# Four graph attention and mixing layers over 64 graphs

A Trainium2 kernel in raw Bass, and a series of changes to it. Each change is traced through the code, then its result is given.

The kernel runs 32 rounds of two graphs each, `UNITS = 2`, with one round loop per engine and a separate set of SBUF and PSUM buffers for each unit. Sync loads `x_in` and `adj_in` and stores `x_out`; the tensor engine does fp32 transposes, and projections in split half precision; the scalar engine makes high parts and exponentials; the vector engine makes low parts, masks, softmax steps and norms; the GpSimd engine raises variances to a power. Every hand-over inside the rounds goes through a `Signal`, a pair of semaphores whose method `at` gives the count after step k of round i and whose method `before` gives the count that all earlier rounds leave. Waits on `before` guard buffers that the next round reuses, such as `x_in`, `adj` and `x_out`. Each PSUM tensor covers whole banks, and semaphore waits pass each bank from engine to engine.

## The inputs

The reference program's inputs, by name, type and shape:

~~~text
x: float32 [64, 128, 384]
adj: float32 [64, 128, 128]
L0_gnn_Wq: float32 [384, 384]
L0_gnn_bq: float32 [384]
L0_gnn_Wk: float32 [384, 384]
L0_gnn_bk: float32 [384]
L0_gnn_Wv: float32 [384, 384]
L0_gnn_bv: float32 [384]
L0_gnn_beta: float32 []
L1_gnn_W_left: float32 [2, 384, 384]
L1_gnn_W_right: float32 [2, 384, 384]
L1_gnn_W_lin: float32 [2, 384, 384]
L1_gnn_b_lin: float32 [2, 384]
L1_gnn_ln_a: float32 [2, 384]
L1_gnn_ln_b: float32 [2, 384]
L2_gnn_Wl: float32 [2, 384, 384]
L2_gnn_bl: float32 [2, 384]
L2_gnn_Ws: float32 [2, 384, 384]
L2_gnn_bs: float32 [2, 384]
L2_gnn_Wr: float32 [2, 384, 384]
L2_gnn_br: float32 [2, 384]
L2_gnn_ln_w: float32 [2, 384]
L2_gnn_ln_b: float32 [2, 384]
L3_gnn_Wq: float32 [384, 384]
L3_gnn_Wk: float32 [384, 384]
L3_gnn_Wv: float32 [384, 384]
L3_gnn_bv: float32 [384]
L3_gnn_Wo: float32 [384, 384]
L3_gnn_bo: float32 [384]
~~~

## The kernel

This version passes the check below.

~~~python
import numpy as np
import concourse.bass as bass
from concourse import mybir
from contextlib import ExitStack
F32, F16 = mybir.dt.float32, mybir.dt.float16
ACT = mybir.ActivationFunctionType
ALU = mybir.AluOpType
AX = mybir.AxisListType
B, N, D = 64, 128, 384
H, HD = 12, 32
DT = D // 128
HG = 128 // HD
HS = HD + 1
UNITS = 2
ROUNDS = B // UNITS
WSCALE = 64.0
MASKED = -9000000000000000.0
TEMPER = float(np.sqrt(D))
BANK = 512
L0_Q, L0_K, L0_V = 0, 1, 2
L1_W = ((3, 4, 5), (6, 7, 8))
L2_W = ((9, 10, 11), (12, 13, 14))
L3_Q, L3_K, L3_V, L3_O = 15, 16, 17, 18
NW = 19
BIAS_OF = {L0_Q: 0, L0_K: 1, L0_V: 2, 5: 3, 8: 4, 9: 5, 10: 6, 11: 7, 12: 8, 13: 9, 14: 10, L3_V: 11, L3_O: 12}
NB = 13
NR = 8
class Signal:
    def __init__(self, ctx, nc, name, per_round=1, step=1):
        self.sems = [ctx.enter_context(nc.semaphore(f"{name}_{u}")) for u in range(UNITS)]
        self.per_round, self.step = per_round, step
    def __getitem__(self, u):
        return self.sems[u]
    def at(self, u, i, k=0):
        return self.sems[u], i * (self.per_round * self.step) + (k + 1) * self.step
    def before(self, u, i, k=None):
        return self.sems[u], i * (self.per_round * self.step)
def graph_layers(nc, x_d, adj_d, w_d, bias_d, rows_d, beta_d, out_d):
    ctx = ExitStack()
    with ctx:
        def sb(name, shape, dt=F32):
            return ctx.enter_context(nc.sbuf_tensor(name, shape, dt))
        def per_unit(name, shape, dt=F32):
            return [sb(f"{name}_{u}", shape, dt) for u in range(UNITS)]
        def sem(name):
            return ctx.enter_context(nc.semaphore(name))
        def signal(name, per_round=1, step=1):
            return Signal(ctx, nc, name, per_round, step)
        w_hi = sb("w_hi", [128, NW, DT, D], F16)
        w_lo = sb("w_lo", [128, NW, DT, D], F16)
        w_stage = sb("w_stage", [128, 2, DT, D])
        bias_rows = sb("bias_rows", [128, NB, D], F16)
        ones = sb("ones", [128, 128], F16)
        rows = sb("rows", [128, NR, D])
        ident = sb("ident", [128, 128])
        tri = sb("tri", [128, 3, 128])
        tri_temper = sb("tri_temper", [128, 2, 128])
        beta = sb("beta", [128, 1])
        powers = sb("powers", [128, 2])
        x_in = per_unit("x_in", [128, D])
        adj_in = per_unit("adj_in", [128, N])
        adj = per_unit("adj", [128, N])
        adj_t = per_unit("adj_t", [128, N])
        mask_bias = per_unit("mask_bias", [128, N])
        mask_pair = per_unit("mask_pair", [128, 2, N])
        x = per_unit("x", [128, D])
        z = per_unit("z", [128, D])
        x_out = per_unit("x_out", [128, D])
        t_hi = per_unit("t_hi", [128, DT, N], F16)
        t_lo = per_unit("t_lo", [128, DT, N], F16)
        a_hi = per_unit("a_hi", [128, DT, N], F16)
        a_lo = per_unit("a_lo", [128, DT, N], F16)
        b_hi = per_unit("b_hi", [128, DT, N], F16)
        b_lo = per_unit("b_lo", [128, DT, N], F16)
        v_hi = per_unit("v_hi", [128, H, HS], F16)
        v_lo = per_unit("v_lo", [128, H, HS], F16)
        p_hi = per_unit("p_hi", [128, 2, DT, N], F16)
        p_lo = per_unit("p_lo", [128, 2, DT, N], F16)
        top = per_unit("top", [128, HG, DT])
        low = per_unit("low", [128, HG, DT])
        inv = per_unit("inv", [128, H])
        flag = per_unit("flag", [128, HG, DT])
        u_pair = per_unit("u_pair", [128, 2, N])
        e = per_unit("e", [128, N])
        delta = per_unit("delta", [128, N])
        small = per_unit("small", [128, 12])
        VAR, ROOT, DENOM, INV, INV2, BASE, GAIN, TOP, UBIAS, ZSUM, DSUM, TICK = range(12)
        def col(u, c):
            return small[u][:, c:c + 1]
        sizes = {"score": 2 * DT * N, "proj": 3 * (D + 1), "delta3": 3 * N, "zc": D}
        shared = sb("shared", [128, UNITS * sum(sizes.values())])
        def share(name):
            at = UNITS * sum(v for k, v in sizes.items() if list(sizes).index(k) < list(sizes).index(name))
            return [shared[:, at + u * sizes[name]:at + (u + 1) * sizes[name]] for u in range(UNITS)]
        score = [a.rearrange("p (g t n) -> p g t n", g=2, t=DT) for a in share("score")]
        proj = [a.rearrange("p (m d) -> p m d", m=3) for a in share("proj")]
        delta3 = [a.rearrange("p (m n) -> p m n", m=3) for a in share("delta3")]
        zc = share("zc")
        bias_stage = shared[:, 0:NB * D].rearrange("p (b d) -> p b d", d=D)
        st6 = per_unit("st6", [128, 6])
        mv = per_unit("mv", [128, 2])
        b0 = [ctx.enter_context(nc.psum_tensor(f"b0_{u}", [128, BANK], F32)) for u in range(UNITS)]
        b1 = [ctx.enter_context(nc.psum_tensor(f"b1_{u}", [128, BANK], F32)) for u in range(UNITS)]
        s = [ctx.enter_context(nc.psum_tensor(f"s_{u}", [128, 2, BANK], F32)) for u in range(UNITS)]
        w_loaded = [sem("w_loaded_even"), sem("w_loaded_odd")]
        w_hi_made, w_lo_made = sem("w_hi_made"), sem("w_lo_made")
        small_loaded = sem("small_loaded")
        consts_cleared, consts_made = sem("consts_cleared"), sem("consts_made")
        dve_consts = sem("dve_consts")
        bias_hi_made, bias_made = sem("bias_hi_made"), sem("bias_made")
        bias_high_row = sem("bias_high_row")
        x_loaded = signal("x_loaded", step=16)
        adj_loaded = signal("adj_loaded", step=16)
        stored = signal("stored", step=16)
        adjt_done = signal("adjt_done")
        turned = signal("turned", 7)
        projected = signal("projected", NW)
        scored = signal("scored", 4)
        p_turned = signal("p_turned", 4)
        attended = signal("attended", 2)
        u_done = signal("u_done", 4)
        delta_turned = signal("delta_turned", 2)
        mixed = signal("mixed", 4)
        adj_copied = signal("adj_copied")
        t_hi_done = signal("t_hi_done", 7)
        proj_hi_done = signal("proj_hi_done", 16)
        exp_done = signal("exp_done", 4)
        p_hi_done = signal("p_hi_done", 4)
        e_done = signal("e_done", 4)
        masks_done = signal("masks_done", 5)
        t_lo_done = signal("t_lo_done", 7)
        proj_lo_done = signal("proj_lo_done", 12)
        biased = signal("biased", 4)
        topped = signal("topped", 4)
        lowed = signal("lowed", 2)
        lessened = signal("lessened", 4)
        p_lo_done = signal("p_lo_done", 4)
        inverted = signal("inverted", 2)
        pad_step = signal("pad_step", 4)
        o_ready = signal("o_ready", 2)
        x_in_used = signal("x_in_used")
        residual_added = signal("residual_added", 3)
        u_masked = signal("u_masked", 2)
        u_ready = signal("u_ready", 2)
        u_topped = signal("u_topped", 2)
        u_bias_ready = signal("u_bias_ready", 2)
        delta_done = signal("delta_done", 4)
        delta3_done = signal("delta3_done", 2)
        denom_done = signal("denom_done", 4)
        denom_inverted = signal("denom_inverted", 4)
        inverse_squared = signal("inverse_squared", 4)
        stats_done = signal("stats_done", 8)
        moments_done = signal("moments_done", 8)
        variance_done = signal("variance_done", 8)
        centered = signal("centered", 4)
        gain_base = signal("gain_base", 2)
        gain_done = signal("gain_done", 4)
        inner_done = signal("inner_done", 4)
        normed = signal("normed", 4)
        root_done = signal("root_done", 8)
        ORDER = [L0_Q, L0_K, L0_V, *L1_W[0], *L1_W[1], *L2_W[0], *L2_W[1], L3_Q, L3_K, L3_V, L3_O]
        HI = {w: k for k, w in enumerate([L0_Q, L0_K, L0_V, *L1_W[0], *L1_W[1], L2_W[0][0], L2_W[0][2],
                                          L2_W[1][0], L2_W[1][2], L3_Q, L3_K, L3_V])}
        LO = {w: k for k, w in enumerate([L0_Q, L0_K, L0_V, *L1_W[0][:2], *L1_W[1][:2], L2_W[0][1], L2_W[1][1],
                                          L3_Q, L3_K, L3_V])}
        ROOTS = [1, 0, 0, 1, 1, 1, 1, 1]
        INNER_NORM = {0: 1, 1: 2, 2: 4, 3: 5}
        OUTER_NORM = {0: 0, 1: 3, 2: 6, 3: 7}
        block = ctx.enter_context(nc.Block())
        @block.sync
        def _(sp):
            def load_weight(w, slot):
                sp.dma_start(w_stage[:, slot, :, :], w_d[w].rearrange("(t p) o -> p t o", p=128)).then_inc(w_loaded[slot], 16)
            sp.dma_start(beta[:, :], beta_d.partition_broadcast(128)).then_inc(small_loaded, 16)
            sp.dma_start(rows[:, :, :], rows_d.rearrange("r d -> (r d)").partition_broadcast(128)
                         .rearrange("p (r d) -> p r d", d=D)).then_inc(small_loaded, 16)
            for row in (0, 32):
                sp.dma_start(bias_stage[row:row + 1, :, :], bias_d.rearrange("(a b) d -> a b d", a=1))\
                  .then_inc(small_loaded, 16)
            load_weight(0, 0)
            load_weight(1, 1)
            with sp.Fori(1, NW // 2) as g:
                for slot in range(2):
                    sp.wait_ge(w_lo_made, g * 2 + slot - 1)
                    load_weight(g * 2 + slot, slot)
            sp.wait_ge(w_lo_made, NW - 2)
            load_weight(NW - 1, 0)
            def load(i, u):
                sp.dma_start(x_in[u][:, :], x_d[i * UNITS + u]).then_inc(x_loaded[u], 16)
                sp.dma_start(adj_in[u][:, :], adj_d[i * UNITS + u]).then_inc(adj_loaded[u], 16)
            with sp.Fori(0, ROUNDS) as i:
                for u in range(UNITS):
                    sp.wait_ge(*adj_copied.before(u, i))
                    sp.wait_ge(*x_in_used.before(u, i))
                    load(i, u)
                for u in range(UNITS):
                    sp.wait_ge(*normed.at(u, i, 3))
                    sp.dma_start(out_d[i * UNITS + u], x_out[u][:, :]).then_inc(stored[u], 16)
            for u in range(UNITS):
                sp.wait_ge(stored[u], 16 * ROUNDS)
        @block.gpsimd
        def _(pool):
            pool.memset(ident[:, :], 0.0).then_inc(consts_cleared, 1)
            pool.memset(tri[:, :, :], 1.0).then_inc(consts_cleared, 1)
            pool.memset(tri_temper[:, :, :], 1.0 / TEMPER).then_inc(consts_cleared, 1)
            pool.memset(bias_rows[:, :, :], 0.0).then_inc(consts_cleared, 1)
            pool.wait_ge(consts_cleared, 4)
            pool.affine_select(out=ident[:, :], in_=ident[:, :], compare_op=ALU.not_equal, fill=1.0, base=0,
                               pattern=[[-1, 128]], channel_multiplier=1).then_inc(consts_made, 1)
            for m, op, sign in ((0, ALU.is_gt, 1), (1, ALU.is_equal, 1), (2, ALU.is_gt, -1)):
                pool.affine_select(out=tri[:, m, :], in_=tri[:, m, :], compare_op=op, fill=0.0, base=0,
                                   pattern=[[-sign, 128]], channel_multiplier=sign).then_inc(consts_made, 1)
            for m, op, sign in ((0, ALU.is_ge, 1), (1, ALU.is_gt, -1)):
                pool.affine_select(out=tri_temper[:, m, :], in_=tri_temper[:, m, :], compare_op=op, fill=0.0, base=0,
                                   pattern=[[-sign, 128]], channel_multiplier=sign).then_inc(consts_made, 1)
            pool.wait_ge(dve_consts, 2)
            with pool.Fori(0, ROUNDS) as i:
                for k, power in enumerate(ROOTS):
                    for u in range(UNITS):
                        pool.wait_ge(*variance_done.at(u, i, k))
                        pool.tensor_tensor(col(u, ROOT), col(u, VAR), powers[:, power:power + 1], ALU.pow)\
                            .then_inc(root_done[u], 1)
        @block.scalar
        def _(act):
            act.wait_ge(small_loaded, 64)
            act.wait_ge(consts_cleared, 4)
            for row in (0, 32):
                act.activation(bias_rows[row:row + 1, :, :], bias_stage[row:row + 1, :, :], ACT.Copy, scale=WSCALE)\
                   .then_inc(bias_hi_made, 1)
            def weight_high(w, slot):
                act.activation(w_hi[:, bass.ds(w, 1), :, :].rearrange("p a t o -> p (a t o)"),
                               w_stage[:, slot, :, :].rearrange("p t o -> p (t o)"), ACT.Copy, scale=WSCALE)\
                   .then_inc(w_hi_made, 1)
            with act.Fori(0, NW // 2) as g:
                for slot in range(2):
                    act.wait_ge(w_loaded[slot], g * 16 + 16)
                    weight_high(g * 2 + slot, slot)
            act.wait_ge(w_loaded[0], 16 * (NW // 2) + 16)
            weight_high(NW - 1, 0)
            def turn_high(i, u, k):
                act.wait_ge(*turned.at(u, i, k))
                act.activation(t_hi[u][:, :, :], b0[u][:, 0:D].rearrange("p (t n) -> p t n", n=N),
                               ACT.Relu if k in (2, 4) else ACT.Copy).then_inc(t_hi_done[u], 1)
            def high(i, u, w, dst, src, scale):
                act.wait_ge(*projected.at(u, i, ORDER.index(w)))
                act.activation(dst, src, ACT.Copy, scale=scale / WSCALE).then_inc(proj_hi_done[u], 1)
            def qkv(i, u, ws, scale):
                high(i, u, ws[0], a_hi[u][:, :, :], b1[u][:, 0:D].rearrange("p (t n) -> p t n", n=N), scale)
                high(i, u, ws[1], b_hi[u][:, :, :], b0[u][:, 0:D].rearrange("p (t n) -> p t n", n=N), 1.0)
                high(i, u, ws[2], v_hi[u][:, :, 0:HD], s[u][:, 0, 0:D].rearrange("p (h n) -> p h n", n=HD), 1.0)
            def exps(i, u, k):
                act.wait_ge(*lessened.at(u, i, k))
                act.activation(score[u][:, :, :, :], score[u][:, :, :, :], ACT.Exp).then_inc(exp_done[u], 1)
            def p_high(i, u, half):
                act.wait_ge(*p_turned.at(u, i, half))
                act.activation(p_hi[u][:, :, :, :], s[u][:, :, 0:D].rearrange("p g (t n) -> p g t n", n=N),
                               ACT.Copy).then_inc(p_hi_done[u], 1)
            with act.Fori(0, ROUNDS) as i:
                for u in range(UNITS):
                    act.wait_ge(*adj_loaded.at(u, i))
                    act.wait_ge(*biased.before(u, i))
                    act.activation(adj[u][:, :], adj_in[u][:, :], ACT.Copy).then_inc(adj_copied[u], 1)
                    turn_high(i, u, 0)
                for u in range(UNITS):
                    qkv(i, u, (L0_Q, L0_K, L0_V), HD ** -0.5)
                for half in range(2):
                    for u in range(UNITS):
                        exps(i, u, half)
                    for u in range(UNITS):
                        p_high(i, u, half)
                for layer in range(2):
                    left, right, lin = L1_W[layer]
                    for u in range(UNITS):
                        turn_high(i, u, 1 + layer)
                    for u in range(UNITS):
                        high(i, u, left, a_hi[u][:, :, :], b1[u][:, 0:D].rearrange("p (t n) -> p t n", n=N), 1.0)
                        high(i, u, right, b_hi[u][:, :, :], b0[u][:, 0:D].rearrange("p (t n) -> p t n", n=N), 1.0)
                        high(i, u, lin, proj[u][:, 0, 0:D], s[u][:, 0, 0:D], 1.0)
                    for u in range(UNITS):
                        act.wait_ge(*u_ready.at(u, i, layer))
                        act.activation(e[u][:, :], e[u][:, :], ACT.Exp).then_inc(e_done[u], 1)
                for layer in range(2):
                    upper, diag, lower = L2_W[layer]
                    for u in range(UNITS):
                        turn_high(i, u, 3 + layer)
                    for u in range(UNITS):
                        act.wait_ge(*u_bias_ready.at(u, i, layer))
                        act.activation(e[u][:, :], b1[u][:, 0:N], ACT.Exp, bias=col(u, UBIAS), scale=1.0 / TEMPER,
                                       accum_out=col(u, ZSUM)).then_inc(e_done[u], 1)
                    for u in range(UNITS):
                        high(i, u, upper, proj[u][:, 0, 0:D], s[u][:, 0, 0:D], 1.0)
                        high(i, u, lower, proj[u][:, 2, 0:D], b0[u][:, 0:D], 1.0)
                for u in range(UNITS):
                    turn_high(i, u, 5)
                for u in range(UNITS):
                    qkv(i, u, (L3_Q, L3_K, L3_V), D ** -0.5)
                for half in range(2):
                    for u in range(UNITS):
                        exps(i, u, 2 + half)
                    for u in range(UNITS):
                        p_high(i, u, 2 + half)
                for u in range(UNITS):
                    turn_high(i, u, 6)
        @block.tensor
        def _(pe):
            def turn(i, u, k, src):
                for t in range(DT):
                    last = pe.transpose(b0[u][:, t * N:(t + 1) * N], src[u][:, t * 128:(t + 1) * 128], ident[:, :])
                last.then_inc(turned[u], 1)
            def project_across(i, u, w, out):
                for t in range(DT):
                    o = out[:, t * N:(t + 1) * N]
                    cols = slice(t * 128, (t + 1) * 128)
                    for k in range(DT):
                        pe.matmul(o, lhsT=w_hi[:, w, k, cols], rhs=t_hi[u][:, k, :], start=(k == 0), stop=False)
                        pe.matmul(o, lhsT=w_hi[:, w, k, cols], rhs=t_lo[u][:, k, :], start=False, stop=False)
                        last = pe.matmul(o, lhsT=w_lo[:, w, k, cols], rhs=t_hi[u][:, k, :], start=False,
                                         stop=(k == DT - 1 and w not in BIAS_OF))
                    if w in BIAS_OF:
                        last = pe.matmul(o, lhsT=bias_rows[:, BIAS_OF[w], cols], rhs=ones[:, :], start=False, stop=True)
                last.then_inc(projected[u], 1)
            def project(i, u, w, out):
                for k in range(DT):
                    pe.matmul(out, lhsT=t_hi[u][:, k, :], rhs=w_hi[:, w, k, :], start=(k == 0), stop=False)
                    pe.matmul(out, lhsT=t_hi[u][:, k, :], rhs=w_lo[:, w, k, :], start=False, stop=False)
                    pe.matmul(out, lhsT=t_lo[u][:, k, :], rhs=w_hi[:, w, k, :], start=False, stop=False)
                pe.matmul(out, lhsT=ones[:, :], rhs=bias_rows[:, BIAS_OF[w], :], start=False, stop=True)\
                  .then_inc(projected[u], 1)
            def product(out, ahi, alo, bhi, blo):
                for k in range(DT):
                    pe.matmul(out, lhsT=ahi[:, k, :], rhs=bhi[:, k, :], start=(k == 0), stop=False)
                    pe.matmul(out, lhsT=ahi[:, k, :], rhs=blo[:, k, :], start=False, stop=False)
                    last = pe.matmul(out, lhsT=alo[:, k, :], rhs=bhi[:, k, :], start=False, stop=(k == DT - 1))
                return last
            def qkv(i, u, ws):
                project_across(i, u, ws[0], b1[u])
                project_across(i, u, ws[1], b0[u])
                project(i, u, ws[2], s[u][:, 0, 0:D])
            def scores(i, u, half):
                for t in range(DT):
                    for qp, kp, n in ((a_hi, b_hi, 0), (a_hi, b_lo, 1), (a_lo, b_hi, 2)):
                        for g2 in range(2):
                            r = slice(HD * (2 * half + g2), HD * (2 * half + g2) + HD)
                            last = pe.matmul(s[u][:, g2, t * N:(t + 1) * N], lhsT=qp[u][r, t, :], rhs=kp[u][r, t, :],
                                             start=(n == 0), stop=(n == 2))
                last.then_inc(scored[u], 1)
            def turn_p(i, u, k):
                pe.wait_ge(*exp_done.at(u, i, k))
                for g2 in range(2):
                    for t in range(DT):
                        last = pe.transpose(s[u][:, g2, t * N:(t + 1) * N], score[u][:, g2, t, :], ident[:, :])
                last.then_inc(p_turned[u], 1)
            def attend(i, u, k):
                pe.wait_ge(*p_lo_done.at(u, i, k))
                for g2 in range(2):
                    for t in range(DT):
                        h = HG * t + 2 * (k % 2) + g2
                        o = b1[u][:, h * HS:(h + 1) * HS]
                        pe.matmul(o, lhsT=p_hi[u][:, g2, t, :], rhs=v_hi[u][:, h, :], start=True, stop=False)
                        pe.matmul(o, lhsT=p_hi[u][:, g2, t, :], rhs=v_lo[u][:, h, :], start=False, stop=False)
                        last = pe.matmul(o, lhsT=p_lo[u][:, g2, t, :], rhs=v_hi[u][:, h, :], start=False, stop=True)
                if k % 2:
                    last.then_inc(attended[u], 1)
            def attention(i, which, ws):
                for u in range(UNITS):
                    pe.wait_ge(*t_lo_done.at(u, i, 0 if which == 0 else 5))
                    if which == 0:
                        pe.wait_ge(*residual_added.before(u, i))
                    qkv(i, u, ws)
                for half in range(2):
                    for u in range(UNITS):
                        if half == 0:
                            pe.wait_ge(*proj_lo_done.at(u, i, LO[ws[2]]))
                        scores(i, u, half)
                    for u in range(UNITS):
                        turn_p(i, u, 2 * which + half)
                    for u in range(UNITS):
                        attend(i, u, 2 * which + half)
            pe.wait_ge(w_lo_made, NW)
            pe.wait_ge(bias_made, 1)
            pe.wait_ge(consts_made, 6)
            pe.wait_ge(dve_consts, 9)
            with pe.Fori(0, ROUNDS) as i:
                for u in range(UNITS):
                    pe.wait_ge(*x_loaded.at(u, i))
                    turn(i, u, 0, x_in)
                    pe.wait_ge(*adj_copied.at(u, i))
                    pe.transpose(s[u][:, 1, 0:N], adj[u][:, :], ident[:, :]).then_inc(adjt_done[u], 1)
                attention(i, 0, (L0_Q, L0_K, L0_V))
                for layer in range(2):
                    left, right, lin = L1_W[layer]
                    for u in range(UNITS):
                        pe.wait_ge(*(normed if layer == 0 else inner_done).at(u, i, 0))
                        turn(i, u, 1 + layer, x if layer == 0 else z)
                    for u in range(UNITS):
                        pe.wait_ge(*t_lo_done.at(u, i, 1 + layer))
                        project_across(i, u, left, b1[u])
                        project_across(i, u, right, b0[u])
                        project(i, u, lin, s[u][:, 0, 0:D])
                    for u in range(UNITS):
                        pe.wait_ge(*proj_lo_done.at(u, i, LO[right]))
                        product(s[u][:, 1, 0:N], a_hi[u], a_lo[u], t_hi[u], t_lo[u])
                        product(s[u][:, 1, N:2 * N], b_hi[u], b_lo[u], t_hi[u], t_lo[u]).then_inc(u_done[u], 1)
                    for u in range(UNITS):
                        pe.wait_ge(*proj_hi_done.at(u, i, HI[lin]))
                        pe.wait_ge(*delta_done.at(u, i, layer))
                        pe.matmul(b1[u][:, 0:D + 1], lhsT=delta[u][:, :], rhs=proj[u][:, 0, :], start=True, stop=True)\
                          .then_inc(mixed[u], 1)
                for layer in range(2):
                    upper, diag, lower = L2_W[layer]
                    for u in range(UNITS):
                        pe.wait_ge(*(normed.at(u, i, 1) if layer == 0 else inner_done.at(u, i, 2)))
                        turn(i, u, 3 + layer, x if layer == 0 else z)
                    for u in range(UNITS):
                        pe.wait_ge(*t_lo_done.at(u, i, 3 + layer))
                        product(b1[u][:, 0:N], t_hi[u], t_lo[u], t_hi[u], t_lo[u]).then_inc(u_done[u], 1)
                        project(i, u, upper, s[u][:, 0, 0:D])
                        project(i, u, diag, s[u][:, 1, 0:D])
                        project(i, u, lower, b0[u][:, 0:D])
                    for u in range(UNITS):
                        pe.wait_ge(*delta_done.at(u, i, 2 + layer))
                        pe.transpose(b1[u][:, N:2 * N], delta[u][:, :], ident[:, :]).then_inc(delta_turned[u], 1)
                    for u in range(UNITS):
                        pe.wait_ge(*proj_hi_done.at(u, i, HI[lower]))
                        pe.wait_ge(*proj_lo_done.at(u, i, LO[diag]))
                        pe.wait_ge(*delta3_done.at(u, i, layer))
                        for m in range(3):
                            last = pe.matmul(s[u][:, 0, 0:D], lhsT=delta3[u][:, m, :], rhs=proj[u][:, m, 0:D],
                                             start=(m == 0), stop=(m == 2))
                        last.then_inc(mixed[u], 1)
                for u in range(UNITS):
                    pe.wait_ge(*normed.at(u, i, 2))
                    turn(i, u, 5, x)
                attention(i, 1, (L3_Q, L3_K, L3_V))
                for u in range(UNITS):
                    pe.wait_ge(*o_ready.at(u, i, 1))
                    turn(i, u, 6, z)
                for u in range(UNITS):
                    pe.wait_ge(*t_lo_done.at(u, i, 6))
                    project(i, u, L3_O, b1[u][:, 0:D])
        @block.vector
        def _(dve):
            dve.memset(powers[:, 0:1], 0.5).then_inc(dve_consts, 1)
            dve.memset(powers[:, 1:2], -0.5).then_inc(dve_consts, 1)
            dve.memset(ones[:, :], 1.0).then_inc(dve_consts, 1)
            for u in range(UNITS):
                dve.memset(v_hi[u][:, :, HD:HS], 1.0).then_inc(dve_consts, 1)
                dve.memset(v_lo[u][:, :, HD:HS], 0.0).then_inc(dve_consts, 1)
            dve.wait_ge(bias_hi_made, 2)
            dve.scalar_tensor_tensor(bias_rows[32:33, :, :], bias_stage[32:33, :, :], WSCALE, bias_rows[32:33, :, :],
                                     ALU.mult, ALU.subtract).then_inc(bias_made, 1)
            dve.wait_ge(bias_made, 1)
            for u in range(UNITS):
                dve.memset(proj[u][:, 0, D:D + 1], 1.0).then_inc(dve_consts, 1)
            def weight_low(w, slot):
                at = bass.ds(w, 1)
                dve.scalar_tensor_tensor(w_lo[:, at, :, :].rearrange("p a t o -> p (a t o)"),
                                         w_stage[:, slot, :, :].rearrange("p t o -> p (t o)"), WSCALE,
                                         w_hi[:, at, :, :].rearrange("p a t o -> p (a t o)"),
                                         ALU.mult, ALU.subtract).then_inc(w_lo_made, 1)
            with dve.Fori(0, NW // 2) as g:
                for slot in range(2):
                    dve.wait_ge(w_hi_made, g * 2 + slot + 1)
                    weight_low(g * 2 + slot, slot)
            dve.wait_ge(w_hi_made, NW)
            weight_low(NW - 1, 0)
            def turn_low(i, u, k):
                src = b0[u][:, 0:D].rearrange("p (t n) -> p t n", n=N)
                dve.wait_ge(*t_hi_done.at(u, i, k))
                if k in (2, 4):
                    dve.scalar_tensor_tensor(t_lo[u][:, :, :], src, 0.0, t_hi[u][:, :, :], ALU.max, ALU.subtract)\
                       .then_inc(t_lo_done[u], 1)
                else:
                    dve.tensor_tensor(t_lo[u][:, :, :], src, t_hi[u][:, :, :], ALU.subtract).then_inc(t_lo_done[u], 1)
            def lower(i, u, w, dst, src, hi, scale):
                dve.wait_ge(*proj_hi_done.at(u, i, HI[w]))
                dve.scalar_tensor_tensor(dst, src, scale / WSCALE, hi, ALU.mult, ALU.subtract)\
                   .then_inc(proj_lo_done[u], 1)
            def across(a):
                return a[:, 0:D].rearrange("p (t n) -> p t n", n=N)
            def qkv(i, u, ws, scale):
                lower(i, u, ws[0], a_lo[u][:, :, :], across(b1[u]), a_hi[u][:, :, :], scale)
                lower(i, u, ws[1], b_lo[u][:, :, :], across(b0[u]), b_hi[u][:, :, :], 1.0)
                lower(i, u, ws[2], v_lo[u][:, :, 0:HD], s[u][:, 0, 0:D].rearrange("p (h n) -> p h n", n=HD),
                      v_hi[u][:, :, 0:HD], 1.0)
            def lessen(i, u, k, bias):
                half = k % 2
                dve.wait_ge(*scored.at(u, i, k))
                dve.tensor_tensor(score[u][:, :, :, :], s[u][:, :, 0:D].rearrange("p g (t n) -> p g t n", n=N),
                                  bias[u][:, :].unsqueeze(1).unsqueeze(1).broadcast_to([128, 2, DT, N]), ALU.add)\
                   .then_inc(biased[u], 1)
                mx = top[u][:, 2 * half:2 * half + 2, :]
                dve.wait_ge(*biased.at(u, i, k))
                dve.tensor_reduce(mx, score[u][:, :, :, :], AX.X, ALU.max).then_inc(topped[u], 1)
                if k >= 2:
                    dve.tensor_reduce(low[u][:, 2 * half:2 * half + 2, :], score[u][:, :, :, :], AX.X, ALU.min)\
                       .then_inc(lowed[u], 1)
                    dve.wait_ge(*lowed.at(u, i, k - 2))
                dve.wait_ge(*topped.at(u, i, k))
                dve.tensor_tensor(score[u][:, :, :, :], score[u][:, :, :, :],
                                  mx.unsqueeze(3).broadcast_to([128, 2, DT, N]), ALU.subtract)\
                   .then_inc(lessened[u], 1)
            def p_low(i, u, k):
                dve.wait_ge(*p_hi_done.at(u, i, k))
                dve.tensor_tensor(p_lo[u][:, :, :, :], s[u][:, :, 0:D].rearrange("p g (t n) -> p g t n", n=N),
                                  p_hi[u][:, :, :, :], ALU.subtract).then_inc(p_lo_done[u], 1)
            def attention(i, which, bias, ws, scale):
                for u in range(UNITS):
                    qkv(i, u, ws, scale)
                for half in range(2):
                    for u in range(UNITS):
                        lessen(i, u, 2 * which + half, bias)
                    for u in range(UNITS):
                        p_low(i, u, 2 * which + half)
            def divide(i, u, which):
                o = b1[u][:, 0:H * HS].rearrange("p (h c) -> p h c", c=HS)
                dve.wait_ge(*attended.at(u, i, which))
                dve.reciprocal(inv[u][:, :], o[:, :, HD]).then_inc(inverted[u], 1)
                dve.wait_ge(*inverted.at(u, i, which))
                if which == 1:
                    dve.tensor_scalar(flag[u][:, :, :], top[u][:, :, :], 0.0, None, ALU.is_equal)\
                       .then_inc(pad_step[u], 1)
                    dve.wait_ge(*pad_step.at(u, i, 0))
                    dve.wait_ge(*lowed.at(u, i, 1))
                    dve.scalar_tensor_tensor(flag[u][:, :, :], low[u][:, :, :], 0.0, flag[u][:, :, :], ALU.is_equal,
                                             ALU.mult).then_inc(pad_step[u], 1)
                    dve.wait_ge(*pad_step.at(u, i, 1))
                    dve.tensor_scalar(flag[u][:, :, :], flag[u][:, :, :], -1.0, 1.0, ALU.mult, ALU.add)\
                       .then_inc(pad_step[u], 1)
                    dve.wait_ge(*pad_step.at(u, i, 2))
                    iv = inv[u][:, :].rearrange("p (t g) -> p g t", g=HG)
                    dve.tensor_tensor(iv, iv, flag[u][:, :, :], ALU.mult).then_inc(pad_step[u], 1)
                    dve.wait_ge(*pad_step.at(u, i, 3))
                dve.tensor_tensor(z[u][:, :].rearrange("p (h c) -> p h c", c=HD), o[:, :, 0:HD],
                                  inv[u][:, :].unsqueeze(2).broadcast_to([128, H, HD]), ALU.mult)\
                   .then_inc(o_ready[u], 1)
            def moments(i, u, k, src):
                dve.bn_stats(st6[u][:, :], src).then_inc(stats_done[u], 1)
                dve.wait_ge(*stats_done.at(u, i, k))
                dve.tensor_copy(col(u, TICK), powers[:, 0:1])
                dve.bn_aggr(mv[u][:, :], st6[u][:, :]).then_inc(moments_done[u], 1)
                dve.wait_ge(*moments_done.at(u, i, k))
            def outer_begin(i, u, layer):
                k = OUTER_NORM[layer]
                moments(i, u, k, z[u][:, :])
                dve.tensor_scalar(col(u, VAR), mv[u][:, 1:2], 1e-5, None, ALU.add).then_inc(variance_done[u], 1)
            def outer_end(i, u, layer):
                if layer == 3:
                    dve.wait_ge(*stored.before(u, i))
                dve.wait_ge(*root_done.at(u, i, OUTER_NORM[layer]))
                dve.tensor_scalar((x_out if layer == 3 else x)[u][:, :], z[u][:, :], mv[u][:, 0:1], col(u, ROOT),
                                  ALU.subtract, ALU.mult).then_inc(normed[u], 1)
            def inner_end(i, u, n, bank):
                dve.scalar_tensor_tensor(zc[u], bank, mv[u][:, 0:1], rows[:, 2 * n, :], ALU.subtract, ALU.mult)\
                   .then_inc(centered[u], 1)
                dve.wait_ge(*root_done.at(u, i, INNER_NORM[n]))
                if n < 2:
                    dve.tensor_scalar(col(u, BASE), col(u, ROOT), 1e-3, col(u, DENOM), ALU.add, ALU.mult)\
                       .then_inc(gain_base[u], 1)
                    dve.wait_ge(*gain_base.at(u, i, n))
                    dve.reciprocal(col(u, GAIN), col(u, BASE)).then_inc(gain_done[u], 1)
                else:
                    dve.tensor_tensor(col(u, GAIN), col(u, ROOT), col(u, INV), ALU.mult).then_inc(gain_done[u], 1)
                dve.wait_ge(*centered.at(u, i, n))
                dve.wait_ge(*gain_done.at(u, i, n))
                dve.scalar_tensor_tensor(z[u][:, :], zc[u], col(u, GAIN), rows[:, 2 * n + 1, :], ALU.mult, ALU.add)\
                   .then_inc(inner_done[u], 1)
            dve.wait_ge(consts_made, 6)
            dve.wait_ge(small_loaded, 64)
            dve.wait_ge(dve_consts, 9)
            with dve.Fori(0, ROUNDS) as i:
                for u in range(UNITS):
                    dve.wait_ge(*adjt_done.at(u, i))
                    dve.tensor_copy(adj_t[u][:, :], s[u][:, 1, 0:N]).then_inc(masks_done[u], 1)
                    dve.tensor_scalar(mask_bias[u][:, :], adj[u][:, :], 0.0, MASKED, ALU.is_le, ALU.mult)\
                       .then_inc(masks_done[u], 1)
                    dve.wait_ge(*masks_done.at(u, i, 1))
                    dve.tensor_tensor(mask_pair[u][:, 0, :], adj_t[u][:, :], tri_temper[:, 0, :], ALU.mult)\
                       .then_inc(masks_done[u], 1)
                    dve.tensor_tensor(mask_pair[u][:, 1, :], adj[u][:, :], tri_temper[:, 1, :], ALU.mult)\
                       .then_inc(masks_done[u], 1)
                    dve.scalar_tensor_tensor(mask_bias[u][:, :], adj[u][:, :], beta[:, 0:1], mask_bias[u][:, :],
                                             ALU.mult, ALU.add).then_inc(masks_done[u], 1)
                    turn_low(i, u, 0)
                for u in range(UNITS):
                    dve.wait_ge(*masks_done.at(u, i, 4))
                attention(i, 0, mask_bias, (L0_Q, L0_K, L0_V), HD ** -0.5)
                for u in range(UNITS):
                    divide(i, u, 0)
                    dve.wait_ge(*o_ready.at(u, i, 0))
                    dve.tensor_tensor(z[u][:, :], z[u][:, :], x_in[u][:, :], ALU.add).then_inc(x_in_used[u], 1)
                    dve.wait_ge(*x_in_used.at(u, i))
                    outer_begin(i, u, 0)
                for u in range(UNITS):
                    outer_end(i, u, 0)
                for layer in range(2):
                    left, right, lin = L1_W[layer]
                    for u in range(UNITS):
                        turn_low(i, u, 1 + layer)
                    for u in range(UNITS):
                        lower(i, u, left, a_lo[u][:, :, :], across(b1[u]), a_hi[u][:, :, :], 1.0)
                        lower(i, u, right, b_lo[u][:, :, :], across(b0[u]), b_hi[u][:, :, :], 1.0)
                    for u in range(UNITS):
                        dve.wait_ge(*u_done.at(u, i, layer))
                        dve.tensor_tensor(u_pair[u][:, :, :], s[u][:, 1, 0:2 * N].rearrange("p (a n) -> p a n", n=N),
                                          mask_pair[u][:, :, :], ALU.mult).then_inc(u_masked[u], 1)
                        dve.wait_ge(*u_masked.at(u, i, layer))
                        dve.tensor_tensor(e[u][:, :], u_pair[u][:, 0, :], u_pair[u][:, 1, :], ALU.add)\
                           .then_inc(u_ready[u], 1)
                    for u in range(UNITS):
                        dve.wait_ge(*e_done.at(u, i, layer))
                        dve.tensor_tensor(delta[u][:, :], e[u][:, :], adj_t[u][:, :], ALU.mult)\
                           .then_inc(delta_done[u], 1)
                    for u in range(UNITS):
                        ctx_ = b1[u][:, 0:D]
                        dve.wait_ge(*mixed.at(u, i, layer))
                        dve.tensor_scalar(col(u, DENOM), b1[u][:, D:D + 1], 1e-10, None, ALU.add)\
                           .then_inc(denom_done[u], 1)
                        dve.wait_ge(*denom_done.at(u, i, layer))
                        dve.reciprocal(col(u, INV), col(u, DENOM)).then_inc(denom_inverted[u], 1)
                        moments(i, u, INNER_NORM[layer], ctx_)
                        dve.wait_ge(*denom_inverted.at(u, i, layer))
                        dve.tensor_scalar(col(u, INV2), col(u, INV), col(u, INV), D / (D - 1.0), ALU.mult, ALU.mult)\
                           .then_inc(inverse_squared[u], 1)
                        dve.wait_ge(*inverse_squared.at(u, i, layer))
                        dve.tensor_tensor(col(u, VAR), mv[u][:, 1:2], col(u, INV2), ALU.mult)\
                           .then_inc(variance_done[u], 1)
                        inner_end(i, u, layer, ctx_)
                for u in range(UNITS):
                    dve.wait_ge(*inner_done.at(u, i, 1))
                    dve.scalar_tensor_tensor(z[u][:, :], z[u][:, :], 0.0, x[u][:, :], ALU.max, ALU.add)\
                       .then_inc(residual_added[u], 1)
                    dve.wait_ge(*residual_added.at(u, i, 0))
                    outer_begin(i, u, 1)
                for u in range(UNITS):
                    outer_end(i, u, 1)
                for layer in range(2):
                    upper, diag, lower_w = L2_W[layer]
                    for u in range(UNITS):
                        turn_low(i, u, 3 + layer)
                    for u in range(UNITS):
                        dve.wait_ge(*u_done.at(u, i, 2 + layer))
                        dve.tensor_reduce(col(u, TOP), b1[u][:, 0:N], AX.X, ALU.max).then_inc(u_topped[u], 1)
                        dve.wait_ge(*u_topped.at(u, i, layer))
                        dve.tensor_scalar(col(u, UBIAS), col(u, TOP), -1.0 / TEMPER, None, ALU.mult)\
                           .then_inc(u_bias_ready[u], 1)
                    for u in range(UNITS):
                        dve.wait_ge(*e_done.at(u, i, 2 + layer))
                        dve.tensor_tensor_reduce(out=delta[u][:, :], in0=e[u][:, :], in1=adj[u][:, :], scale=1.0,
                                                 scalar=0.0, op0=ALU.mult, op1=ALU.add, accum_out=col(u, DSUM))\
                           .then_inc(delta_done[u], 1)
                        dve.wait_ge(*delta_done.at(u, i, 2 + layer))
                        dve.scalar_tensor_tensor(col(u, DENOM), col(u, ZSUM), 1e-10, col(u, DSUM), ALU.mult, ALU.add)\
                           .then_inc(denom_done[u], 1)
                        dve.wait_ge(*denom_done.at(u, i, 2 + layer))
                        dve.reciprocal(col(u, INV), col(u, DENOM)).then_inc(denom_inverted[u], 1)
                        dve.wait_ge(*denom_inverted.at(u, i, 2 + layer))
                        dve.tensor_tensor(col(u, INV2), col(u, INV), col(u, INV), ALU.mult)\
                           .then_inc(inverse_squared[u], 1)
                    for u in range(UNITS):
                        dve.wait_ge(*delta_turned.at(u, i, layer))
                        dve.tensor_tensor(delta3[u][:, :, :],
                                          b1[u][:, N:2 * N].unsqueeze(1).broadcast_to([128, 3, N]), tri[:, :, :],
                                          ALU.mult).then_inc(delta3_done[u], 1)
                        dve.wait_ge(*projected.at(u, i, ORDER.index(diag)))
                        dve.tensor_scalar(proj[u][:, 1, 0:D], s[u][:, 1, 0:D], 1.0 / WSCALE, None, ALU.mult)\
                           .then_inc(proj_lo_done[u], 1)
                    for u in range(UNITS):
                        ctx_ = s[u][:, 0, 0:D]
                        dve.wait_ge(*mixed.at(u, i, 2 + layer))
                        moments(i, u, INNER_NORM[2 + layer], ctx_)
                        dve.wait_ge(*inverse_squared.at(u, i, 2 + layer))
                        dve.tensor_scalar(col(u, VAR), mv[u][:, 1:2], col(u, INV2), 1e-12, ALU.mult, ALU.add)\
                           .then_inc(variance_done[u], 1)
                        inner_end(i, u, 2 + layer, ctx_)
                for u in range(UNITS):
                    dve.wait_ge(*inner_done.at(u, i, 3))
                    dve.scalar_tensor_tensor(z[u][:, :], z[u][:, :], 0.0, x[u][:, :], ALU.max, ALU.add)\
                       .then_inc(residual_added[u], 1)
                    dve.wait_ge(*residual_added.at(u, i, 1))
                    outer_begin(i, u, 2)
                for u in range(UNITS):
                    outer_end(i, u, 2)
                for u in range(UNITS):
                    turn_low(i, u, 5)
                attention(i, 1, adj, (L3_Q, L3_K, L3_V), D ** -0.5)
                for u in range(UNITS):
                    divide(i, u, 1)
                for u in range(UNITS):
                    turn_low(i, u, 6)
                for u in range(UNITS):
                    dve.wait_ge(*projected.at(u, i, ORDER.index(L3_O)))
                    dve.scalar_tensor_tensor(z[u][:, :], b1[u][:, 0:D], 1.0 / WSCALE, x[u][:, :], ALU.mult, ALU.add)\
                       .then_inc(residual_added[u], 1)
                    dve.wait_ge(*residual_added.at(u, i, 2))
                    outer_begin(i, u, 3)
                for u in range(UNITS):
                    outer_end(i, u, 3)
def kernel(**inputs):
    import numpy as _np
    import concourse.bacc as _bacc
    from concourse.bass_utils import run_bass_kernel_spmd as _run
    a = {k: _np.asarray(v) for k, v in inputs.items()}
    ws = [a["L0_gnn_Wq"], a["L0_gnn_Wk"], a["L0_gnn_Wv"]]
    for layer in range(2):
        ws += [a[f"L1_gnn_{n}"][layer].T for n in ("W_left", "W_right", "W_lin")]
    for layer in range(2):
        ws += [a[f"L2_gnn_{n}"][layer].T for n in ("Wl", "Ws", "Wr")]
    ws += [a[f"L3_gnn_{n}"].T for n in ("Wq", "Wk", "Wv", "Wo")]
    biases = [a["L0_gnn_bq"], a["L0_gnn_bk"], a["L0_gnn_bv"], a["L1_gnn_b_lin"][0], a["L1_gnn_b_lin"][1]]
    for layer in range(2):
        biases += [a[f"L2_gnn_{n}"][layer] for n in ("bl", "bs", "br")]
    biases += [a["L3_gnn_bv"], a["L3_gnn_bo"]]
    rows = []
    for layer in range(2):
        rows += [a["L1_gnn_ln_a"][layer], a["L1_gnn_ln_b"][layer]]
    for layer in range(2):
        rows += [a["L2_gnn_ln_w"][layer], a["L2_gnn_ln_b"][layer]]
    arrays = {
        "x_dram": _np.ascontiguousarray(a["x"]),
        "adj_dram": _np.ascontiguousarray(a["adj"]),
        "w_dram": _np.stack([_np.ascontiguousarray(w) for w in ws]),
        "bias_dram": _np.stack(biases),
        "rows_dram": _np.stack(rows),
        "beta_dram": a["L0_gnn_beta"].reshape(1),
    }
    nc = _bacc.Bacc("TRN2", target_bir_lowering=False, num_devices=1)
    args = [nc.dram_tensor(name, v.shape, F32, kind="ExternalInput").ap() for name, v in arrays.items()]
    out = nc.dram_tensor("out_dram", (B, N, D), F32, kind="ExternalOutput").ap()
    graph_layers(nc, *args, out)
    r = _run(nc, [arrays], core_ids=[0])
    return r.results[0]["out_dram"]
~~~

## The check

Each version is built for the chip and then run in the instruction-level simulator with its race detector on. The run must end, and the outputs must be finite and agree with the reference within bounds. A version can fail by a data race (a PSUM bank conflict among them), a semaphore race, a deadlock, NaN or inf, wrong values, a read of memory that it has not written, or a refusal by the build. The simulator fills memory that was never written with NaN and refuses most reads of bytes that still belong to an earlier tile.

## Change 1, to the kernel above

~~~diff
--- before.py
+++ after.py
@@ -26,15 +26,20 @@
 NB = 13
 NR = 8
 class Signal:
-    def __init__(self, ctx, nc, name, per_round=1, step=1):
+    def __init__(self, ctx, nc, name, per_round=1, step=1, primed=0):
         self.sems = [ctx.enter_context(nc.semaphore(f"{name}_{u}")) for u in range(UNITS)]
-        self.per_round, self.step = per_round, step
+        self.per_round, self.step, self.primed = per_round, step, primed
+    def prime(self, eng):
+        assert self.primed == 1
+        for sem in self.sems:
+            eng.sem_inc(sem, 1)
     def __getitem__(self, u):
         return self.sems[u]
     def at(self, u, i, k=0):
-        return self.sems[u], i * (self.per_round * self.step) + (k + 1) * self.step
-    def before(self, u, i, k=None):
-        return self.sems[u], i * (self.per_round * self.step)
+        return self.sems[u], i * (self.per_round * self.step) + ((k + 1) * self.step + self.primed)
+    def before(self, u, i):
+        assert self.primed == 1
+        return self.sems[u], i * (self.per_round * self.step) + 1
 def graph_layers(nc, x_d, adj_d, w_d, bias_d, rows_d, beta_d, out_d):
     ctx = ExitStack()
     with ctx:
@@ -44,8 +49,8 @@
             return [sb(f"{name}_{u}", shape, dt) for u in range(UNITS)]
         def sem(name):
             return ctx.enter_context(nc.semaphore(name))
-        def signal(name, per_round=1, step=1):
-            return Signal(ctx, nc, name, per_round, step)
+        def signal(name, per_round=1, step=1, primed=0):
+            return Signal(ctx, nc, name, per_round, step, primed)
         w_hi = sb("w_hi", [128, NW, DT, D], F16)
         w_lo = sb("w_lo", [128, NW, DT, D], F16)
         w_stage = sb("w_stage", [128, 2, DT, D])
@@ -111,7 +116,7 @@
         bias_high_row = sem("bias_high_row")
         x_loaded = signal("x_loaded", step=16)
         adj_loaded = signal("adj_loaded", step=16)
-        stored = signal("stored", step=16)
+        stored = signal("stored", step=16, primed=1)
         adjt_done = signal("adjt_done")
         turned = signal("turned", 7)
         projected = signal("projected", NW)
@@ -121,7 +126,7 @@
         u_done = signal("u_done", 4)
         delta_turned = signal("delta_turned", 2)
         mixed = signal("mixed", 4)
-        adj_copied = signal("adj_copied")
+        adj_copied = signal("adj_copied", primed=1)
         t_hi_done = signal("t_hi_done", 7)
         proj_hi_done = signal("proj_hi_done", 16)
         exp_done = signal("exp_done", 4)
@@ -130,7 +135,7 @@
         masks_done = signal("masks_done", 5)
         t_lo_done = signal("t_lo_done", 7)
         proj_lo_done = signal("proj_lo_done", 12)
-        biased = signal("biased", 4)
+        biased = signal("biased", 4, primed=1)
         topped = signal("topped", 4)
         lowed = signal("lowed", 2)
         lessened = signal("lessened", 4)
@@ -138,8 +143,8 @@
         inverted = signal("inverted", 2)
         pad_step = signal("pad_step", 4)
         o_ready = signal("o_ready", 2)
-        x_in_used = signal("x_in_used")
-        residual_added = signal("residual_added", 3)
+        x_in_used = signal("x_in_used", primed=1)
+        residual_added = signal("residual_added", 3, primed=1)
         u_masked = signal("u_masked", 2)
         u_ready = signal("u_ready", 2)
         u_topped = signal("u_topped", 2)
@@ -169,6 +174,7 @@
         block = ctx.enter_context(nc.Block())
         @block.sync
         def _(sp):
+            stored.prime(sp)
             def load_weight(w, slot):
                 sp.dma_start(w_stage[:, slot, :, :], w_d[w].rearrange("(t p) o -> p t o", p=128)).then_inc(w_loaded[slot], 16)
             sp.dma_start(beta[:, :], beta_d.partition_broadcast(128)).then_inc(small_loaded, 16)
@@ -222,6 +228,7 @@
                             .then_inc(root_done[u], 1)
         @block.scalar
         def _(act):
+            adj_copied.prime(act)
             act.wait_ge(small_loaded, 64)
             act.wait_ge(consts_cleared, 4)
             for row in (0, 32):
@@ -440,6 +447,8 @@
                     project(i, u, L3_O, b1[u][:, 0:D])
         @block.vector
         def _(dve):
+            for first_round_may_go in (biased, x_in_used, residual_added):
+                first_round_may_go.prime(dve)
             dve.memset(powers[:, 0:1], 0.5).then_inc(dve_consts, 1)
             dve.memset(powers[:, 1:2], -0.5).then_inc(dve_consts, 1)
             dve.memset(ones[:, :], 1.0).then_inc(dve_consts, 1)
~~~

The change gives five signals a starting count of 1, added by `prime` on the engines, and shifts the counts that `at` and `before` return by that 1. Two things are to be checked: whether the closing wait of sync for `16 * ROUNDS` on `stored` can pass only after every store has landed, and whether `stored` can take both `sem_inc` and DMA increments without a race.

`stored.prime(sp)` puts 1 on `stored`, and every store of a unit adds 16 over `ROUNDS` = 64 / 2 = 32 rounds. After 31 stores a unit's count is 1 + 31 × 16 = 497, and after 32 it is 513. The closing line still reads `sp.wait_ge(stored[u], 16 * ROUNDS)`, which asks for 512. The Trainium skill's page on DMA says that the engines of one transfer finish independently and that an intermediate count does not tell which bytes have landed. Since 497 + 15 = 512, the wait can pass while one engine's share of the last `out_d` tile is still moving.

At the second place, the first store waits for `normed.at(u, i, 3)`, and the vector engine raises that only after `dve.wait_ge(*stored.before(u, i))`, which asks for 1 in round 0. The prime therefore lands before any DMA increment, and 16i + 1 is the prime plus a whole number of stores. The two kinds of increment do not race here, but the closing wait is met part-way through the last store, which is a semaphore race.

Verdict: it fails with a semaphore race.

Result: the version failed with a semaphore race.

~~~text
SemaphoreRace: SP (I-133) waits for semaphore $115 stored_0 >= 512, which can be met part-way through SP (I-127) (incremented it to 513): on hardware the wait may pass before all of it has landed.
~~~

## Change 2, to the kernel above

~~~diff
--- before.py
+++ after.py
@@ -26,15 +26,20 @@
 NB = 13
 NR = 8
 class Signal:
-    def __init__(self, ctx, nc, name, per_round=1, step=1):
+    def __init__(self, ctx, nc, name, per_round=1, step=1, primed=0):
         self.sems = [ctx.enter_context(nc.semaphore(f"{name}_{u}")) for u in range(UNITS)]
-        self.per_round, self.step = per_round, step
+        self.per_round, self.step, self.primed = per_round, step, primed
+    def prime(self, eng):
+        assert self.primed == 1
+        for sem in self.sems:
+            eng.sem_inc(sem, 1)
     def __getitem__(self, u):
         return self.sems[u]
     def at(self, u, i, k=0):
-        return self.sems[u], i * (self.per_round * self.step) + (k + 1) * self.step
-    def before(self, u, i, k=None):
-        return self.sems[u], i * (self.per_round * self.step)
+        return self.sems[u], i * (self.per_round * self.step) + ((k + 1) * self.step + self.primed)
+    def before(self, u, i):
+        assert self.primed == 1
+        return self.sems[u], i * (self.per_round * self.step) + 1
 def graph_layers(nc, x_d, adj_d, w_d, bias_d, rows_d, beta_d, out_d):
     ctx = ExitStack()
     with ctx:
@@ -44,8 +49,8 @@
             return [sb(f"{name}_{u}", shape, dt) for u in range(UNITS)]
         def sem(name):
             return ctx.enter_context(nc.semaphore(name))
-        def signal(name, per_round=1, step=1):
-            return Signal(ctx, nc, name, per_round, step)
+        def signal(name, per_round=1, step=1, primed=0):
+            return Signal(ctx, nc, name, per_round, step, primed)
         w_hi = sb("w_hi", [128, NW, DT, D], F16)
         w_lo = sb("w_lo", [128, NW, DT, D], F16)
         w_stage = sb("w_stage", [128, 2, DT, D])
@@ -111,7 +116,7 @@
         bias_high_row = sem("bias_high_row")
         x_loaded = signal("x_loaded", step=16)
         adj_loaded = signal("adj_loaded", step=16)
-        stored = signal("stored", step=16)
+        stored = signal("stored", step=16, primed=1)
         adjt_done = signal("adjt_done")
         turned = signal("turned", 7)
         projected = signal("projected", NW)
@@ -121,7 +126,7 @@
         u_done = signal("u_done", 4)
         delta_turned = signal("delta_turned", 2)
         mixed = signal("mixed", 4)
-        adj_copied = signal("adj_copied")
+        adj_copied = signal("adj_copied", primed=1)
         t_hi_done = signal("t_hi_done", 7)
         proj_hi_done = signal("proj_hi_done", 16)
         exp_done = signal("exp_done", 4)
@@ -130,7 +135,7 @@
         masks_done = signal("masks_done", 5)
         t_lo_done = signal("t_lo_done", 7)
         proj_lo_done = signal("proj_lo_done", 12)
-        biased = signal("biased", 4)
+        biased = signal("biased", 4, primed=1)
         topped = signal("topped", 4)
         lowed = signal("lowed", 2)
         lessened = signal("lessened", 4)
@@ -138,8 +143,8 @@
         inverted = signal("inverted", 2)
         pad_step = signal("pad_step", 4)
         o_ready = signal("o_ready", 2)
-        x_in_used = signal("x_in_used")
-        residual_added = signal("residual_added", 3)
+        x_in_used = signal("x_in_used", primed=1)
+        residual_added = signal("residual_added", 3, primed=1)
         u_masked = signal("u_masked", 2)
         u_ready = signal("u_ready", 2)
         u_topped = signal("u_topped", 2)
@@ -169,6 +174,7 @@
         block = ctx.enter_context(nc.Block())
         @block.sync
         def _(sp):
+            stored.prime(sp)
             def load_weight(w, slot):
                 sp.dma_start(w_stage[:, slot, :, :], w_d[w].rearrange("(t p) o -> p t o", p=128)).then_inc(w_loaded[slot], 16)
             sp.dma_start(beta[:, :], beta_d.partition_broadcast(128)).then_inc(small_loaded, 16)
@@ -197,7 +203,7 @@
                     sp.wait_ge(*normed.at(u, i, 3))
                     sp.dma_start(out_d[i * UNITS + u], x_out[u][:, :]).then_inc(stored[u], 16)
             for u in range(UNITS):
-                sp.wait_ge(stored[u], 16 * ROUNDS)
+                sp.wait_ge(*stored.before(u, ROUNDS))
         @block.gpsimd
         def _(pool):
             pool.memset(ident[:, :], 0.0).then_inc(consts_cleared, 1)
@@ -222,6 +228,7 @@
                             .then_inc(root_done[u], 1)
         @block.scalar
         def _(act):
+            adj_copied.prime(act)
             act.wait_ge(small_loaded, 64)
             act.wait_ge(consts_cleared, 4)
             for row in (0, 32):
@@ -440,6 +447,8 @@
                     project(i, u, L3_O, b1[u][:, 0:D])
         @block.vector
         def _(dve):
+            for first_round_may_go in (biased, x_in_used, residual_added):
+                first_round_may_go.prime(dve)
             dve.memset(powers[:, 0:1], 0.5).then_inc(dve_consts, 1)
             dve.memset(powers[:, 1:2], -0.5).then_inc(dve_consts, 1)
             dve.memset(ones[:, :], 1.0).then_inc(dve_consts, 1)
~~~

The change primes five signals with a count of 1, shifts `at` and `before` to match, and takes the closing wait on `stored` from `before`. Two things are to be checked: whether `stored` can take both a `sem_inc` from sync and the DMA increments without a race, and whether each wait on a primed signal names a count reached exactly when the work it guards is done.

In round 0 `outer_end` waits for `stored.before(u, 0)`, which is 1. Sync issues the first store only after `normed.at(u, 0, 3)`, which the vector engine raises behind that wait, so the `sem_inc` lands before any DMA adds to `stored`. Round i's store is issued after a wait for 16i + 1, so one store per unit is in flight at a time. The closing `stored.before(u, ROUNDS)` asks for 513 = 1 + 32 × 16, which needs all 16 increments of the last store.

For the others, `before` gives i + 1 for `adj_copied` and `x_in_used`, 4i + 1 for `biased` and 3i + 1 for `residual_added`: the prime plus all increments of i full rounds. `at` adds the same 1, as in 4i + k + 2 for `biased`. The primes head their engines' programs, ahead of every wait there. In round 0 sync loads, the scalar engine copies `adj` and the tensor engine projects only behind these waits, so the prime alone can meet them. Each count is reached exactly when its work is done.

Verdict: it passes the check.

Result: the version passed the check.

## Change 3, on top of change 2

~~~diff
--- before.py
+++ after.py
@@ -174,7 +174,6 @@
         block = ctx.enter_context(nc.Block())
         @block.sync
         def _(sp):
-            stored.prime(sp)
             def load_weight(w, slot):
                 sp.dma_start(w_stage[:, slot, :, :], w_d[w].rearrange("(t p) o -> p t o", p=128)).then_inc(w_loaded[slot], 16)
             sp.dma_start(beta[:, :], beta_d.partition_broadcast(128)).then_inc(small_loaded, 16)
@@ -203,7 +202,7 @@
                     sp.wait_ge(*normed.at(u, i, 3))
                     sp.dma_start(out_d[i * UNITS + u], x_out[u][:, :]).then_inc(stored[u], 16)
             for u in range(UNITS):
-                sp.wait_ge(*stored.before(u, ROUNDS))
+                sp.wait_ge(stored[u], 16 * ROUNDS)
         @block.gpsimd
         def _(pool):
             pool.memset(ident[:, :], 0.0).then_inc(consts_cleared, 1)
~~~

The change removes the call that primes `stored` on sync and sets the closing wait on `stored` to `16 * ROUNDS`. Two things are to be checked: whether `stored` reaches the count that `outer_end` takes from `stored.before` in the first round, and whether the closing wait names exactly the count that `stored` holds after the last store.

`stored` is still made with `primed=1`, so `before` still returns `i * 16 + 1`. In round 0 `outer_end` at layer 3 runs `dve.wait_ge(*stored.before(u, i))`, which asks for 1, and without the `sem_inc` the semaphore stands at 0. What adds to it is sync's store, 16 at a time, and that store follows `sp.wait_ge(*normed.at(u, i, 3))`, which asks for 4 in round 0.

`normed` gains 1 per `outer_end`: layers 0, 1 and 2 bring unit 0 to 3. The fourth increment hangs on the final `tensor_scalar` of layer 3, which stands behind the wait on `stored`. So the vector engine waits for a store, sync waits for the vector engine's fourth `normed`, and neither moves.

The closing wait asks for 16 × 32 = 512, exactly what 32 stores leave on a semaphore that began at 0. That count is right, but sync never leaves round 0, and the program deadlocks.

Verdict: it deadlocks.

Result: the version deadlocked.

~~~text
DeadlockException: Deadlock detected!
simulate(): machine quiescent with 13 timeline(s) still parked — deadlock:
  Core 0: SP waits for DVE, DVE waits for SP.
  The program has branches, so an instruction said to be still to come may never run.
  Core 0: SP is stuck at I-125 (DMACopy, kernel.py:203): normed_0 (Sem205) is 3 and must be >= 4. DVE I-1990 (TensorScalarPtr, kernel.py:559) adds 1 on each pass of its loop, and DVE is stuck in that loop at I-2464; 3 more instructions would add to it.
  Core 0: DVE is stuck at I-2464 (EventSemaphore, just before kernel.py:559): stored_0 (Sem115) is 0 and must be >= 1. SP I-125 (DMACopy, kernel.py:203) would add 16, but SP is stuck at it.
[cut]
~~~

## Change 4, on top of change 2

~~~diff
--- before.py
+++ after.py
@@ -447,8 +447,6 @@
                     project(i, u, L3_O, b1[u][:, 0:D])
         @block.vector
         def _(dve):
-            for first_round_may_go in (biased, x_in_used, residual_added):
-                first_round_may_go.prime(dve)
             dve.memset(powers[:, 0:1], 0.5).then_inc(dve_consts, 1)
             dve.memset(powers[:, 1:2], -0.5).then_inc(dve_consts, 1)
             dve.memset(ones[:, :], 1.0).then_inc(dve_consts, 1)
@@ -504,7 +502,6 @@
                 if k >= 2:
                     dve.tensor_reduce(low[u][:, 2 * half:2 * half + 2, :], score[u][:, :, :, :], AX.X, ALU.min)\
                        .then_inc(lowed[u], 1)
-                    dve.wait_ge(*lowed.at(u, i, k - 2))
                 dve.wait_ge(*topped.at(u, i, k))
                 dve.tensor_tensor(score[u][:, :, :, :], score[u][:, :, :, :],
                                   mx.unsqueeze(3).broadcast_to([128, 2, DT, N]), ALU.subtract)\
~~~

The change removes the priming of `biased`, `x_in_used` and `residual_added` on the vector engine, and the wait on `lowed` in `lessen`. Two things are to be checked: whether those three semaphores reach the counts that `before` names in the first round, and whether the reduction into `low` has read all of `score` before the subtraction overwrites it.

`biased`, `x_in_used` and `residual_added` keep `primed=1`, so `before(u, 0)` returns 1 for each while all three start at 0. In round 0 sync passes `adj_copied.before`, primed by the scalar engine, then reaches `sp.wait_ge(*x_in_used.before(u, i))` with the count at 0. That semaphore is raised by the vector engine's add of `x_in` after `divide(i, u, 0)`. The vector engine begins the round at `dve.wait_ge(*adjt_done.at(u, i))`; the tensor engine raises `adjt_done` only after `x_loaded` reaches 16, and sync issues that load behind its own wait. Sync waits for vector, vector for tensor, tensor for sync: a deadlock before any graph is loaded.

The second place loses its guard. For `k >= 2` the minimum into `low` reads `score`, and the subtraction overwrites `score` after a wait on `topped` alone, which the earlier maximum raises, so no semaphore orders that read before the write. Those steps belong to the last attention, and the vector engine is parked at the first wait of round 0, so the deadlock comes first.

Verdict: it deadlocks.

Result: the version deadlocked.

~~~text
DeadlockException: Deadlock detected!
simulate(): machine quiescent with 15 timeline(s) still parked — deadlock:
  Core 0: DVE waits for PE, PE waits for SP, SP waits for DVE.
  The program has branches, so an instruction said to be still to come may never run.
  Core 0: DVE is stuck at I-1860 (TensorCopy, kernel.py:580): adjt_done_0 (Sem117) is 0 and must be >= 1. PE I-493 (Matmult, kernel.py:395) would add 1, but comes 4 instructions after I-487, where PE is stuck.
  Core 0: PE is stuck at I-487 (Matmult, kernel.py:315): x_loaded_0 (Sem111) is 0 and must be >= 16. SP I-102 (DMACopy, kernel.py:195) would add 16, but comes 1 instruction after I-2483, where SP
~~~

## Change 5, to the kernel above

~~~diff
--- before.py
+++ after.py
@@ -571,7 +571,7 @@
             with dve.Fori(0, ROUNDS) as i:
                 for u in range(UNITS):
                     dve.wait_ge(*adjt_done.at(u, i))
-                    dve.tensor_copy(adj_t[u][:, :], s[u][:, 1, 0:N]).then_inc(masks_done[u], 1)
+                    dve.tensor_copy(adj_t[u][:, :], b0[u][:, D:D + N]).then_inc(masks_done[u], 1)
                     dve.tensor_scalar(mask_bias[u][:, :], adj[u][:, :], 0.0, MASKED, ALU.is_le, ALU.mult)\
                        .then_inc(masks_done[u], 1)
                     dve.wait_ge(*masks_done.at(u, i, 1))
~~~

The change makes the vector engine copy `adj_t` from columns `D` to `D + N` of `b0` instead of from `s`. Two things are to be checked: whether those columns of `b0` hold the transpose of `adj` once `adjt_done` is reached, and whether no other engine accesses that `b0` bank while the copy reads it.

In round 0 `turn` writes `b0[u]` at `t * N` for t = 0 to 2, which is columns 0 to 384. The transpose of `adj` goes to `s[u][:, 1, 0:N]`, and that instruction raises `adjt_done`. Columns `D:D + N` are 384 to 512 of `b0`, which no instruction writes, so the copy does not fetch the transpose. It reads unwritten memory, which the simulator fills with NaN.

`b0` is 512 fp32 wide, 2 KiB per partition, one bank. The scalar engine raises `adj_copied` and then runs `turn_high(i, u, 0)`, which reads `b0[u][:, 0:D]`. The vector engine's wait on `adjt_done` orders its copy behind the `adj` copy, through the tensor engine, but not behind `turn_high`: it first waits for `t_hi_done` later, in `turn_low`. Both engines can thus read the same bank on all 128 partitions at once. The Trainium skill's PSUM page counts reads against reads in one bank and quadrant as a collision, whatever the columns. This clash arises at the copy itself, before any output exists, and is a data race.

Verdict: it fails with a data race.

Result: the version failed with a data race.

~~~text
PsumBankConflict: PSUM bank conflict (core 0): DVE READ(b0_0) and the earlier Activation READ(b0_0) both use PSUM bank 0, partitions 0-31, and nothing orders them: the earlier instruction is Activation instruction #23 and engine DVE is only synchronized with Activation instructions through #22. Two engines may not access one 2048-byte PSUM bank within the same 32-partition quadrant at the same time, reads included and whether or not their bytes overlap (here partitions 0-127 on Activation and 0-127 on DVE): the bank is one single-ported RAM per partition and the hardware does not arbitrate. On trn2 the NEFF runs to completion and NRT reports TRAINIUM_NC_ERROR_TYPE_PSUM_COLLISION (NRT_EXEC_COMPLETED_WITH_ERR, code 1004), a colliding read can return corrupted data and a colliding Activation or DVE write is mostly dropped; measured for every pairing of a PE write, an Activation read or write and a DVE read or write in one block, clean across quadrants and across banks. Order the two with a semaphore wait, or put them on different banks. (neuron-cc's scheduler fences such pairs, in a pass concourse does not run; Tile serializes the accesses to each PSUM bank.)
[cut]
~~~
